# A change to a kernel

A Trainium2 kernel in Tile for eight cores. Each change is traced through the code before it is run; then its result is given, and at the end why.

## The inputs

From the reference program:

~~~python
kernel_name = 'mk_prb_d2_jaxref_r8_e7b4b1'
~~~

The reference program's inputs, by name, type and shape, before any split over the cores:

~~~text
L0_attn_x: bfloat16 [4, 1024, 128]
L0_attn_ln1_w: bfloat16 [128]
L0_attn_ln1_b: bfloat16 [128]
L0_attn_Wqk: bfloat16 [32, 128]
L0_attn_bqk: bfloat16 [32]
L0_attn_Wv: bfloat16 [256, 128]
L0_attn_bv: bfloat16 [256]
L0_attn_Wg: bfloat16 [256, 128]
L0_attn_bg: bfloat16 [256]
L0_attn_Wo: bfloat16 [128, 256]
L0_attn_bo: bfloat16 [128]
L0_attn_ln2_w: bfloat16 [128]
L0_attn_ln2_b: bfloat16 [128]
L0_attn_gamma: bfloat16 [4, 32]
L0_attn_beta: bfloat16 [4, 32]
L0_attn_pos_emb: bfloat16 [65]
L0_ffn_centroids: bfloat16 [64, 128]
L0_ffn_expert_biases: bfloat16 [64]
L0_ffn_Ws_up: bfloat16 [128, 64]
L0_ffn_Ws_down: bfloat16 [64, 128]
L0_ffn_W_up: bfloat16 [64, 128, 64]
L0_ffn_W_down: bfloat16 [64, 64, 128]
L1_attn_Wv: bfloat16 [128, 128]
L1_attn_bv: bfloat16 [128]
L1_attn_Wo: bfloat16 [128, 128]
L1_attn_bo: bfloat16 [128]
L1_ffn_gate_w: bfloat16 [8, 128]
L1_ffn_gate_b: bfloat16 [8]
L1_ffn_w0: bfloat16 [8, 256, 128]
L1_ffn_b0: bfloat16 [8, 256]
L1_ffn_w1: bfloat16 [8, 256, 128]
L1_ffn_b1: bfloat16 [8, 256]
L1_ffn_w2: bfloat16 [8, 128, 256]
L1_ffn_b2: bfloat16 [8, 128]
~~~

## The kernel

This version passes the check below. Parts that the changes do not touch are left out, as marked.

~~~python
from contextlib import ExitStack
import numpy as np
import ml_dtypes
from concourse import mybir, bass
from concourse.libnrt import PhysicalAddress, get_dma_mask_from_physical, logical_to_physical_core_id
BF = mybir.dt.bfloat16
HF = mybir.dt.float16
F32 = mybir.dt.float32
ACT = mybir.ActivationFunctionType
ALU = mybir.AluOpType
AX = mybir.AxisListType
EPS = 1e-5
# ... lines 13 to 26 left out
def _consts():
    c = np.zeros((128, 128 * 3 + 127), np.float32)
    c[:, 0:128] = np.eye(128)
    for m in range(128):
        h, d = divmod(m, 32)
# ... lines 32 to 55 left out
def kernel(tc, ins, outs):
    nc = tc.nc
    V, S, T, P = nc.vector, nc.scalar, nc.tensor, nc.gpsimd
    sp = nc.sync
# ... lines 60 to 62 left out
    H2 = range(2)
    EN = mybir.EngineType
    with tc.sbuf_pool(name="per", bufs=1) as per, tc.psum_pool(name="ps", bufs=2) as ps, ExitStack() as stp, ExitStack() as st0, ExitStack() as st1, ExitStack() as st2:
        l0 = st0.enter_context(tc.sbuf_pool(name="l0", bufs=1))
        pools = {"wk": l0, "sb": l0, "px": stp.enter_context(tc.psum_pool(name="px0", bufs=2))}
        def big(name, shape=(128, 2, 512), dt=F32):
            return pools["px"].tile(list(shape), dt, name=name, tag="big", bufs=2)
        def unit(name, shape=(128, 512), dt=F32):
            return pools["px"].tile(list(shape), dt, name=name, tag="unit", bufs=2)
        def tq32(name):
            return pools["px"].tile([128, 512], F32, name=name, tag="tq", bufs=2)
        def tp32(name):
            return ps.tile([128, 512], F32, name=name, tag="tp", bufs=2)
        def tpbf(name, shape, dt=BF):
            return ps.tile(shape, dt, name=name, tag="tp", bufs=2)
        def acc(name, shape=(128, 512)):
            return ps.tile(list(shape), F32, name=name, tag="acc", bufs=2)
        def keep(name, shape, dt=BF, bufs=1):
            return per.tile(list(shape), dt, name=name, bufs=bufs)
        def sb(name, shape, dt=BF):
            return pools["sb"].tile(list(shape), dt, name=name)
        def wkt(shape, dt, name, bufs=2):
            return pools["wk"].tile(list(shape), dt, name=name, bufs=bufs)
# ... lines 86 to 89 left out
        kvr = keep("kvr", [64, 256], HF)
        xall = keep("xall", [128, 2, 512])
        wup = sb("wup", [128, 64, 64])
# ... lines 93 to 97 left out
        sp.dma_start(out=x_sb[:].rearrange("p (s u) d -> p s u d", s=2), in_=ins["L0_attn_x"][0, :, :].rearrange("(s p u) d -> p s u d", s=2, u=2))
        cent = sb("cent", [64, 128])
        S.dma_start(out=cent[:], in_=ins["L0_ffn_centroids"][:, :])
        wupm = sb("wupm", [128, 8, 64])
        sp.dma_start(out=wupm[:], in_=ins["L0_ffn_W_up"][:, :, :].rearrange("e d f -> d e f"))
        eb = sb("eb", [128, 64])
        S.dma_start(out=eb[:], in_=ins["L0_ffn_expert_biases"][:].unsqueeze(0).to_broadcast([128, 64]))
        S.preload_act_table_set("silu_and_others")
        cst = keep("cst", [128, 128 * 3 + 127])
        sp.dma_start(out=cst[:], in_=cst_d[:, :])
        ident, perm, bsel = cst[:, 0:128], cst[:, 128:256], cst[:, 256:384]
        vrow = sb("vrow", [7, 128])
        S.dma_start(out=vrow[0:1, :], in_=ins["L0_attn_ln1_w"][:].unsqueeze(0))
        S.dma_start(out=vrow[1:2, :], in_=ins["L0_attn_ln1_b"][:].unsqueeze(0))
        S.dma_start(out=vrow[2:3, :], in_=ins["L0_attn_gamma"][:, :].rearrange("h d -> (h d)").unsqueeze(0))
        S.dma_start(out=vrow[3:4, :], in_=ins["L0_attn_beta"][:, :].rearrange("h d -> (h d)").unsqueeze(0))
        S.dma_start(out=vrow[4:6, :], in_=ins["L0_attn_bg"][:].rearrange("(c p) -> c p", c=2))
        S.dma_start(out=vrow[6:7, :].rearrange("p (a b) -> p a b", a=4), in_=ins["L0_attn_bqk"][:].unsqueeze(0).unsqueeze(1).to_broadcast([1, 4, 32]))
        wdnm = sb("wdnm", [128, 4, 128])
        wqkn = sb("wqkn", [32, 128])
        sp.dma_start(out=wqkn[:], in_=ins["L0_attn_Wqk"][:, :])
        wvn = sb("wvn", [128, 2, 128])
        sp.dma_start(out=wvn[:], in_=ins["L0_attn_Wv"][:, :].rearrange("(c p) d -> p c d", c=2))
        wgn = sb("wgn", [128, 2, 128])
        sp.dma_start(out=wgn[:], in_=ins["L0_attn_Wg"][:, :].rearrange("(c p) d -> p c d", c=2))
        pe_col = sb("pe_col", [33, 1])
        sp.dma_start(out=pe_col[:], in_=ins["L0_attn_pos_emb"][0:33].unsqueeze(1))
        rows = keep("rows", [128, 736])
        P.memset(rows[:].bitcast(mybir.dt.uint32), 0)
        sp.dma_start(out=rows[0:1, 32:288], in_=ins["L0_attn_bv"][:].unsqueeze(0))
        sp.dma_start(out=wdnm[:], in_=ins["L0_ffn_W_down"][:, :, :].rearrange("e f d -> (e f) d").rearrange("(k p) d -> p k d", p=128))
        rope = sb("rope", [128, 2, 512], HF)
        pid = sp.partition_id()
        sp.dma_start(out=rope[:], in_=rope_d[bass.ds((pid % 2) * 128, 128), :].rearrange("p (a n) -> p a n", a=2))
        wsu = sb("wsu", [128, 64])
        sp.dma_start(out=wsu[:], in_=ins["L0_ffn_Ws_up"][:, :])
        wsd = sb("wsd", [64, 128])
        sp.dma_start(out=wsd[:], in_=ins["L0_ffn_Ws_down"][:, :])
        won = sb("won", [128, 256])
        sp.dma_start(out=won[:], in_=ins["L0_attn_Wo"][:, :])
        sp.dma_start(out=rows[0:1, 608:736], in_=ins["L0_attn_ln2_b"][:].unsqueeze(0))
        wn = sb("wn", [128, 6, 128])
        ln2w = sb("ln2w", [128, 128])
        ld = {}
        sp.dma_start(out=wn[:, 2:4, :], in_=ins["L1_ffn_w1"][0, :, :].rearrange("(c p) d -> p c d", c=2))
        sp.dma_start(out=wn[:, 0:2, :], in_=ins["L1_ffn_w0"][0, :, :].rearrange("(c p) d -> p c d", c=2))
        sp.dma_start(out=wn[:, 4:6, :], in_=ins["L1_ffn_w2"][0, :, :].rearrange("d (c p) -> d c p", c=2))
        sp.dma_start(out=ln2w[:], in_=ins["L0_attn_ln2_w"][:].unsqueeze(0).to_broadcast([128, 128]))
        sp.dma_start(out=rows[0:1, 288:416], in_=ins["L0_attn_bo"][:].unsqueeze(0))
        def late_loads():
            ld["gb1"] = keep("gb1", [128, 8])
            sp.dma_start(out=ld["gb1"][:], in_=ins["L1_ffn_gate_b"][:].unsqueeze(0).to_broadcast([128, 8]))
            ld["gwn"] = sb("gwn", [8, 128])
            sp.dma_start(out=ld["gwn"][:], in_=ins["L1_ffn_gate_w"][:, :])
            ld["b01n"] = sb("b01n", [32, 128])
            sp.dma_start(out=ld["b01n"][0:16, :], in_=ins["L1_ffn_b0"][:, :].rearrange("e (c p) -> (e c) p", c=2))
            sp.dma_start(out=ld["b01n"][16:32, :], in_=ins["L1_ffn_b1"][:, :].rearrange("e (c p) -> (e c) p", c=2))
            ld["wv1n"] = sb("wv1n", [64, 128])
            sp.dma_start(out=ld["wv1n"][:], in_=ins["L1_attn_Wv"][:, :])
            ld["b2n"] = keep("b2n", [8, 128])
            sp.dma_start(out=ld["b2n"][:], in_=ins["L1_ffn_b2"][:, :])
            ld["bvb"] = keep("bvb", [128, 64])
            sp.dma_start(out=ld["bvb"][:], in_=ins["L1_attn_bv"][:].unsqueeze(0).to_broadcast([128, 64]))
            sp.dma_start(out=rows[0:1, 416:480], in_=ins["L1_attn_bv"][:].unsqueeze(0))
            sp.dma_start(out=rows[0:1, 480:608], in_=ins["L1_attn_bo"][:].unsqueeze(0))
            ld["wo1n"] = keep("wo1n", [128, 128])
            sp.dma_start(out=ld["wo1n"][:], in_=ins["L1_attn_Wo"][:, :])
# ... lines 165 to 167 left out
        P.memset(evw[:, 1024:2048], 0)
        mhalf = keep("mhalf", [128, 8], F32)
        P.memset(mhalf[:], -0.5)
        ones = keep("ones", [128, 512])
        P.memset(ones[:], 1.0)
        btab = sb("btab", [128, 128])
        P.memset(btab[:], -1e30)
        kvx = sb("kvx", [64, 256], HF)
        P.memset(kvx[:], 0.0)
        cc = st2.enter_context(tc.collective(replica_groups=GROUP, shared_outs=[kvr[:], xall[:], ev[:], wup[:], wdn[:]] + [w[:] for w in wl1], sems=8))
# ... lines 178 to 185 left out
        def spread(dst, src, sem):
            return cc.remote_dma_broadcast_einops(dst, src, remote_sem=cc.sems[sem], repeat="R p f -> S p R f")
        def transp(dst, src):
            T.transpose(dst, src, (idh[:] if src.dtype == HF else ident)[0:src.shape[0], 0:src.shape[0]])
        def ln_stats(src3, name, n=4):
            st = keep("st_" + name, [128, n, 6], F32)
            mv = keep("mv_" + name, [128, n, 2], F32)
            for t in range(n):
                V.bn_stats(st[:, t, :], src3[:, t, :])
            for t in range(n):
                V.bn_aggr(mv[:, t, :], st[:, t, :])
            return mv
        def rstd_of(mv, name, n=4):
            ve = keep("ve_" + name, [128, n], F32)
            V.tensor_scalar(ve[:], mv[:, :, 1], 1.0, EPS, ALU.mult, ALU.add)
            rs = keep("rs_" + name, [128, n], F32)
            P.tensor_tensor(rs[:], ve[:], mhalf[:, 0:n], ALU.pow)
            return rs
        mv0 = ln_stats(x_sb, "l0", 4)
        rs0 = rstd_of(mv0, "l0", n=4)
        ve0b = sb("ve0b", [128, 4], F32)
        V.tensor_scalar(ve0b[:], mv0[:, :, 1], 1.0 + EPS, EPS * EPS, ALU.mult, ALU.add)
        rs0b = sb("rs0b", [128, 4], F32)
        P.tensor_tensor(rs0b[:], ve0b[:], mhalf[:, 0:4], ALU.pow)
        n_up = spread(wup[:].rearrange("p (r e) f -> p r (e f)", r=8), wupm[:].rearrange("p e f -> p (e f)"), 3)
        idf = keep("idf", [128, 128], F32)
        V.tensor_copy(idf[:], ident)
        idh = keep("idh", [128, 128], HF)
        V.tensor_copy(idh[:], ident)
        def warm(n):
            dm = unit("dm")
            for _ in range(n):
                T.matmul(dm[:], warmt[:, 0:128], warmt[:], start=True, stop=True)
        pw = tpbf("pw0", [128, 8, 128])
        warm(7)
        transp(pw[:, 0, 0:64], cent[:])
# ... lines 222 to 229 stand in the diff
        pts = [acc("pt_xn0"), acc("pt_xn1")]
        for t in range(4):
            V.tensor_scalar(xn32[:, t, :], x_sb[:, t, :], mv0[:, t, 0:1], rs0[:, t:t + 1], ALU.subtract, ALU.mult)
            T.transpose(pts[t // 2][:, 128 * (t % 2):128 * (t % 2) + 128], xn32[:, t, :], idf[:])
# ... lines 234 to 239 stand in the diff
            if t == 1:
                cc.wait_inc(cc.sems[3], n_up, acquire=[wup[:]])
        n_dn = spread(wdn[:].rearrange("p (r e) f -> p r (e f)", r=8), wdnm[:].rearrange("p e f -> p (e f)"), 4)
        warm(3)
# ... lines 244 to 285 stand in the diff
            eng.tensor_tensor(hws[k][:], hss[k][:], cwb[h, q // 4][:, 4 * (q % 4):4 * (q % 4) + 4, :], ALU.mult)
        def down(k):
            h, q = divmod(k, 8)
            for j in range(4):
# ... lines 290 to 296 stand in the diff
        msk, wsel, wsum, wrec = r2([128, 2, 64], F32, "msk"), r2([128, 2, 64], F32, "wsel"), r2([128, 2], F32, "wsum"), r2([128, 2], F32, "wrec")
        cw, cwT = r2([128, 2, 64], HF, "cw"), r2([128, 256], HF, "cwT")
        for h in H2:
            P.memset(cwT[h][64:128, :], 0.0)
        vcol = sb("vcol", [128, 7], F32)
        wqkT = sb("wqkT", [128, 4, 32])
        x1T = sb("x1T", [128, 512], HF)
        wvgT = sb("wvgT", [128, 4, 128])
        wvT, wgT = wvgT[:, 0:2, :], wvgT[:, 2:4, :]
        vr = sb("vr", [1, 127])
        toe = nc.dram_tensor("toe", [64, 127], BF)
        toe_view = toe[:, :].rearrange("a b -> (a b)")[63:63 + 64 * 126].rearrange("(i j) -> i j", j=126)[:, 0:64]
# ... lines 309 to 316 stand in the diff
        pw1 = tpbf("pw1", [128, 6, 128])
        transp(pw1[:, 5, 0:7], vrow[:])
        transp(pw1[:, 4, 0:32], wqkn[:])
        for c in H2:
# ... lines 321 to 333 stand in the diff
        for t in H2:
            for h in H2:
                V.match_replace(repl[h][:, t, :], top8[h][:, t, :], biased[h][:, t, :], -3.0e38)
        for h in H2:
            V.tensor_tensor(msk[h][:], repl[h][:], biased[h][:], ALU.not_equal)
        for h in H2:
            V.scalar_tensor_tensor(wsel[h][:], th[h][:], 1.0, msk[h][:], ALU.add, ALU.mult)
        for h in H2:
            V.reduce_sum(wsum[h][:], wsel[h][:], AX.X)
        for h in H2:
            V.tensor_scalar(wsum[h][:], wsum[h][:], 2e-8, None, ALU.add)
        for h in H2:
# ... lines 346 to 364 stand in the diff
            cwb[h, q] = wkt([128, 16, 256], HF, "cwb", bufs=3)
            for a in H2:
                src = cw_d[h][:, :].rearrange("(k a) n -> a k n", a=2)[a:a + 1, 16 * q:16 * q + 16, :].to_broadcast([64, 16, 256])
                sp.dma_start(out=cwb[h, q][64 * a:64 * a + 64, :, :], in_=src)
        cw_load(0, 1)
        for a in H2:
            sp.dma_start(out=btab[64 * a:64 * a + 64, 64 * a:64 * a + 64], in_=toe_view)
        cw_load(1, 0)
        cw_load(1, 1)
        late_loads()
        b2n, bvb, gb1 = ld["b2n"], ld["bvb"], ld["gb1"]
        hh = sb("hh", [128, 512], HF)
        vtok = sb("vtok", [128, 4, 256], HF)
        r1 = sb("r1", [128, 512], HF)
        r2_ = sb("r2_", [128, 512], HF)
# ... lines 380 to 392 stand in the diff
            T.matmul(phs[:], perm, hh[:], start=True, stop=True)
            P.tensor_tensor(r1[:], hh[:], rope[:, 0, :], ALU.mult)
            st["phs"] = phs
        def g_rope():
# ... lines 397 to 407 stand in the diff
            for b in range(4):
                T.matmul(psq[:, 128 * b:128 * b + 128], rb[0:32, 128 * b:128 * b + 128], ra[0:32, 128 * b:128 * b + 128], start=False, stop=True, skip_group_check=True)
# ... lines 410 to 428 stand in the diff
            for c in H2:
                transp(pw[:, c, :], won[:, 128 * c:128 * c + 128])
            woT = sb("woT", [128, 2, 128])
            S.copy(woT[:], pw[:])
            st["woT"] = woT
        kvs = sb("kvs", [64, 256], HF)
        og = sb("og", [128, 2, 512], HF)
        def g_out(c):
            if c == 0:
# ... lines 438 to 444 stand in the diff
        def g_proj():
            woT = st["woT"]
            pyt = tp32("py")
            py = pyt[:].rearrange("p (t d) -> p t d", t=4)
            for t in range(4):
                for c in range(2):
                    T.matmul(py[:, t, :], og[:, c, 256 * (t // 2):256 * (t // 2) + 256].rearrange("e (p u) -> e u p", u=2)[:, t % 2, :], woT[:, c, :], start=(c == 0), stop=False)
                T.matmul(py[:, t, :], ones[:, 0:128], rows[:, 288:416], start=False, stop=True)
            mvy = ln_stats(py, "y")
            st["rsy"] = rstd_of(mvy, "y")
            for t in range(4):
                V.scalar_tensor_tensor(ylw[:, t, :], py[:, t, :], mvy[:, t, 0:1], ln2w[:], ALU.subtract, ALU.mult)
        x1 = keep("x1", [128, 4, 128], F32)
        xb32 = keep("xb32", [128, 4, 128], F32)
        xbT = keep("xbT", [128, 512])
        xbT32 = keep("xbT32", [128, 512], F32)
        gbc = [keep("gbc%d" % h, [128, 8, 256]) for h in H2]
        wgT8 = keep("wgT8", [8, 512])
        wg_d = [nc.dram_tensor("wg_d%d" % h, [8, 256], BF) for h in H2]
        bcol = keep("bcol", [128, 32], F32)
        gwT = keep("gwT", [128, 8], F32)
        wvT1 = keep("wvT1", [128, 64])
        wvp = keep("wvp", [128, 8, 32])
        bvp = keep("bvp", [1, 8, 32])
        bvc = keep("bvc", [128, 2], F32)
        wop = keep("wop", [128, 16, 4, 32])
        woT1 = keep("woT1", [128, 16, 128])
        vaug = keep("vaug", [128, 8, 8, 32])
        wm = [sb("wm%d" % k, [128, 2, 128]) for k in range(3)]
        n_w = {}
        def w_prep(k):
            pw = tpbf("pwl", [128, 2, 128])
            for j in H2:
                transp(pw[:, j, :], wn[:, 2 * k + j, :])
            S.copy(wm[k][:], pw[:])
            n_w[k] = spread(wl1[k][:].rearrange("p e j h -> p e (j h)"), wm[k][:].rearrange("p j h -> p (j h)"), 5 + k)
        def w_wait(k):
            cc.wait_inc(cc.sems[5 + k], n_w[k], acquire=[wl1[k][:]])
        def l1_small(ld):
            pw = tpbf("pw2", [128, 8, 128])
            transp(pw[:, 0, 0:32], ld["b01n"][:])
            transp(pw[:, 1, 0:8], ld["gwn"][:])
            transp(pw[:, 2, 0:64], ld["wv1n"][:])
# ... lines 488 to 490 left out
        def l1_pool(ld):
            P.memset(bvp[:], 0.0)
            P.tensor_copy(bvp[:, :, 0:8], rows[0:1, 416:480].rearrange("p (h j) -> p h j", j=8))
            P.memset(wvp[:], 0.0)
            P.tensor_copy(wvp[:, :, 0:8], wvT1[:].rearrange("p (h j) -> p h j", j=8))
            P.memset(vaug[:].rearrange("p a b c -> p (a b c)").bitcast(mybir.dt.uint32), 0)
            P.memset(vaug[:, :, :, 8:9], 1.0)
        def l1_pool2(ld):
            P.memset(wop[:].rearrange("p a b c -> p (a b c)").bitcast(mybir.dt.uint32), 0)
            P.tensor_copy(wop[:, :, :, 0:8], ld["wo1n"][:].rearrange("p (q j) -> p q j", j=8).unsqueeze(2).to_broadcast([128, 16, 4, 8]))
        def l1_bias():
            pbv = tp32("pbv")
            for s in H2:
                T.matmul(pbv[:, s:s + 1], bvp[:, 4 * s:4 * s + 4, :].rearrange("p a b -> p (a b)"), ones[0:1, 0:1], start=True, stop=True)
            V.tensor_copy(bvc[:], pbv[:, 0:2])
        def wo_prep(hlf):
            pw = tpbf("pw3", [128, 8, 128])
            for j in range(8):
                transp(pw[:, j, :], wop[:, 8 * hlf + j, :, :].rearrange("p a b -> p (a b)"))
            V.tensor_copy(woT1[:, 8 * hlf:8 * hlf + 8, :], pw[:])
        def l1_norm_a(h):
            for t in H2:
                V.scalar_tensor_tensor(x1[:, 2 * h + t, :], ylw[:, 2 * h + t, :], st["rsy"][:, 2 * h + t:2 * h + t + 1], yffs[h][:, t, :], ALU.mult, ALU.add)
            mv1 = ln_stats(x1[:, 2 * h:2 * h + 2, :], "l1%d" % h, 2)
            st["mv1"], st["rs1"] = mv1, rstd_of(mv1, "l1%d" % h, n=2)
        def l1_norm_b(h):
            mv1, rs1 = st["mv1"], st["rs1"]
            pt = tp32("pt_xb")
            for t in H2:
                V.tensor_scalar(xb32[:, 2 * h + t, :], x1[:, 2 * h + t, :], mv1[:, t, 0:1], rs1[:, t:t + 1], ALU.subtract, ALU.mult)
                T.transpose(pt[:, 128 * t:128 * t + 128], xb32[:, 2 * h + t, :], idf[:])
            S.copy(xbT[:, 256 * h:256 * h + 256], pt[:, 0:256])
            V.tensor_copy(xbT32[:, 256 * h:256 * h + 256], pt[:, 0:256])
        def l1_router(h, gb1):
# ... lines 525 to 529 left out
            V.tensor_tensor(lg[:], lgv, gb1[:].unsqueeze(1).to_broadcast([128, 2, 8]), ALU.add)
# ... lines 531 to 536 left out
            S.activation(dt_[:], df[:], ACT.Tanh, scale=0.5)
            m1 = keep("m1%d" % h, [128, 2, 8], F32)
            V.tensor_tensor(m1[:], lg[:], srt[:, :, 0:1].to_broadcast([128, 2, 8]), ALU.is_equal)
            m2 = keep("m2%d" % h, [128, 2, 8], F32)
            V.tensor_tensor(m2[:], lg[:], srt[:, :, 1:2].to_broadcast([128, 2, 8]), ALU.is_ge)
            wlo = keep("wlo%d" % h, [128, 2, 1], F32)
            V.tensor_scalar(wlo[:], dt_[:], -0.5, 0.5, ALU.mult, ALU.add)
            V.tensor_tensor(m1[:], m1[:], dt_[:].to_broadcast([128, 2, 8]), ALU.mult)
            V.tensor_tensor(m2[:], m2[:], wlo[:].to_broadcast([128, 2, 8]), ALU.mult)
            wg8 = keep("wg8%d" % h, [128, 2, 8])
            V.tensor_tensor(wg8[:], m1[:], m2[:], ALU.add)
            pt = tpbf("pt_wg", [8, 256])
            for t in H2:
                transp(pt[:, 128 * t:128 * t + 128], wg8[:, t, :])
            V.tensor_copy(wgT8[:, 256 * h:256 * h + 256], pt[:])
            sp.dma_start(out=wg_d[h][:, :], in_=wgT8[:, 256 * h:256 * h + 256])
            sp.dma_start(out=gbc[h][:], in_=wg_d[h][:, :].unsqueeze(0).to_broadcast([128, 8, 256]))
        g1s, g2s, ats, p0s = {}, {}, {}, {}
        def f_up(n):
            h, q = divmod(n, 4)
            xs = xbT[:, 256 * h:256 * h + 256]
            g1s[n] = keep("g1", [128, 4, 256], bufs=6)
            for i in H2:
                ph1 = unit("ph1", (128, 2, 256))
                for j in H2:
                    T.matmul(ph1[:, j, :], w1T[:, 2 * q + i, j, :], xs, start=True, stop=True)
                for j in H2:
                    m = 2 * i + j
                    S.activation(g1s[n][:, m, :], ph1[:, j, :], ACT.Silu, bias=bcol[:, 16 + 4 * q + m:17 + 4 * q + m])
        def f_gate(n):
            h, q = divmod(n, 4)
            g2s[n] = keep("g2", [128, 4, 256], bufs=3)
            eng = V if n in (0, 3, 6) else P
            eng.tensor_tensor(g2s[n][:].rearrange("p (e c) n -> p e c n", c=2), g1s[n][:].rearrange("p (e c) n -> p e c n", c=2),
                              gbc[h][:, 2 * q:2 * q + 2, :].unsqueeze(2).to_broadcast([128, 2, 2, 256]), ALU.mult)
        def f_lin(n):
            h, q = divmod(n, 4)
            xs = xbT[:, 256 * h:256 * h + 256]
            ats[n] = keep("at", [128, 4, 256], bufs=3)
            for i in H2:
# ... lines 577 to 579 left out
                for j in (2 * i, 2 * i + 1):
                    V.scalar_tensor_tensor(ats[n][:, j, :], ph0[:, 256 * (j % 2):256 * (j % 2) + 256], bcol[:, 4 * q + j:4 * q + j + 1], g2s[n][:, j, :], ALU.add, ALU.mult)
        def f_init():
            y1 = acc("y1", (128, 4, 128))
            for t in range(4):
                T.matmul(y1[:, t, :], ones[:, 0:128], rows[:, 480:608], start=(t == 0), stop=False, skip_group_check=True)
            st["y1"] = y1
        def f_bias(h):
            for t in H2:
                T.matmul(st["y1"][:, 2 * h + t, :], wgT8[:, 256 * h + 128 * t:256 * h + 128 * t + 128], b2n[:], start=False, stop=False, skip_group_check=True)
        def f_down(n):
            h, q = divmod(n, 4)
            for j in range(4):
                for t in range(2):
                    T.matmul(st["y1"][:, 2 * h + t, :], ats[n][:, j, 128 * t:128 * t + 128], w2T[:, 2 * q + j // 2, j % 2, :],
                             start=False, stop=(q == 3 and j == 3), skip_group_check=True)
        pT = keep("pT", [128, 2, 2, 512])
        def heads(s, hf, eng):
            pp = tp32("pp")
            T.matmul(pp[:], wvp[:, 4 * s:4 * s + 4, :].rearrange("p a b -> p (a b)"), xall[:, hf, :], start=True, stop=True)
            if eng is S:
                S.activation(pT[:, s, hf, :], pp[:], ACT.Identity, bias=bvc[:, s:s + 1])
            else:
                V.tensor_scalar(pT[:, s, hf, :], pp[:], bvc[:, s:s + 1], None, ALU.add)
        def values(hf):
            pvt = tp32("pvt")
            pv4 = pvt[:, 0:256].rearrange("p (k n) -> p k n", k=4)
            for t in range(4):
# ... lines 608 to 688 stand in the diff
        w_wait(0)
        w_wait(2)
        l1_norm_b(1)
        for arm in tc.SwitchCoreId([EN.Pool], n=512):
            r = arm.logical % 8
            _, pa, m = _peer(arm, r ^ 1)
            cc.remote_dma(xall[:, r % 2, :], xbT[:], remote_sem=cc.sems[1], pid=pa.pnc, routing_id=pa.rid, dma_engine_mask=m)
            P.tensor_copy(xall[:, r % 2, :], xbT[:])
            cc.wait_inc(cc.sems[1], bin(m).count("1"), acquire=[xall[:]])
        f_gate(0)
        f_up(4)
        l1_router(1, gb1)
        f_gate(1)
        f_lin(0)
        f_up(5)
        f_gate(2)
        f_down(0)
        f_lin(1)
        heads(0, 0, V)
        heads(0, 1, V)
        f_gate(3)
        f_up(6)
        values(0)
        values(1)
        f_down(1)
        f_lin(2)
        f_gate(4)
        f_up(7)
# ... lines 717 to 722 left out
        def f_done():
            f_down(7)
            V.tensor_tensor(base[:], st["y1"][:], x1[:], ALU.add)
        pre = S.preload_act_table_set("natural_log_exp_and_others")
        st0.close()
        stp.close()
        pools["px"] = stp.enter_context(tc.psum_pool(name="px1", bufs=2, reuse_waits="tile"))
        l1 = st0.enter_context(tc.sbuf_pool(name="l1", bufs=1, reuse_waits="tile"))
# ... lines 731 to 745 left out
        def scores(step, u):
# ... lines 747 to 750 left out
            for (i, j0, n) in chunks[ci]:
                for g in (2 * u, 2 * u + 1):
                    T.matmul(sc[:, g % 2, off:off + 128 * n], pTs[32 * g:32 * g + 32, 128 * i:128 * i + 128],
                             pTs[32 * g:32 * g + 32, 128 * j0:128 * (j0 + n)], start=True, stop=True, tile_position=(32 * g, 0),
                             skip_group_check=True)
                off += 128 * n
            S.activation(Es[s][:, 2 * u:2 * u + 2, ci, :], sc[:], ACT.Exp, scale=sc_inv)
        avs = {}
        def av_of(s):
            if s not in avs:
                avs[s] = [acc("av0"), acc("av1")]
            return avs[s]
        def av_direct(s, ci):
            av = av_of(s)
            off = 0
            for (i, j0, n) in chunks[ci]:
                j = j0
                while j < j0 + n:
                    je = min(j0 + n, 4 if j < 4 else 8)
                    o = off + 128 * (j - j0)
                    for g in range(4):
                        T.matmul(av[j // 4][32 * g:32 * g + 32, 128 * (j % 4):128 * (j % 4) + 128 * (je - j)],
                                 vaug[:, i, 4 * s + g, :], Es[s][:, g, ci, o:o + 128 * (je - j)],
                                 start=(i == 0), stop=(i == 7), tile_position=(0, 32 * g), skip_group_check=True)
                    j = je
                off += 128 * n
        def flip(s, grp):
            ptt = tpbf("ptt", [128, 2, 4, 128])
            for r, (i, j) in enumerate(grp):
                cj, off = where[(i, j)]
                for g in range(4):
                    transp(ptt[:, r, g, :], Es[s][:, g, cj, off:off + 128])
            ET = wkt([128, 2, 4, 128], BF, "ET", bufs=8)
            V.tensor_copy(ET[:, 0:len(grp)], ptt[:, 0:len(grp)])
            return ET
        def av_flip(s, grp, ET):
            av = av_of(s)
            for r, (i, j) in enumerate(grp):
                for g in range(4):
                    T.matmul(av[i // 4][32 * g:32 * g + 32, 128 * (i % 4):128 * (i % 4) + 128],
                             vaug[:, j, 4 * s + g, :], ET[:, r, g, :], start=False, stop=(j == 7), tile_position=(0, 32 * g), skip_group_check=True)
        osbs = {}
        def norm_a(s):
            for hf in range(2):
                osbs[s, hf] = wkt([128, 512], BF, "osb")
                if s == 0 or hf == 1:
                    V.tensor_scalar(osbs[s, hf][:], av_of(s)[hf][:], SHRINK, None, ALU.mult)
                else:
                    S.mul(osbs[s, hf][:], av_of(s)[hf][:], SHRINK)
        def norm_b(s):
            for hf in range(2):
# ... lines 802 to 804 left out
                lns = wkt([128, 512], F32, "lns")
                S.activation(lns[:], pss[:], ACT.Ln)
                rc = wkt([128, 512], BF, "rc")
                S.activation(rc[:], lns[:], ACT.Exp, scale=-1.0)
                for u in range(2):
                    V.tensor_tensor(onrm[:, s, u, :, hf, :, :].rearrange("p x s2 y -> p s2 y x"),
                                    osb.rearrange("p (s2 u y x) -> p u s2 y x", s2=2, u=2, y=8)[:, u],
                                    rc[:].rearrange("p (s2 u y x) -> p u s2 y x", s2=2, u=2, y=8)[:, u], ALU.mult)
        flag = {}
        def guard_a():
            flag["sq"] = wkt([128, 64, 8], F32, "sq", bufs=1)
            va = vaug[:].rearrange("p k h j -> p (k h) j")[:, :, 0:8]
            P.tensor_tensor(flag["sq"][:], va, va, ALU.mult)
        def guard_b():
            n2 = wkt([128, 64], F32, "n2", bufs=1)
            V.reduce_sum(n2[:], flag["sq"][:], AX.X)
            flag["nm"] = wkt([128, 1], F32, "nm", bufs=1)
# ... lines 822 to 825 left out
        def guard_d():
            gm = wkt([1, 1], F32, "gm", bufs=1)
            V.reduce_max(gm[:], flag["pm"][0:1, 0:128], AX.X)
            flag["gi"] = wkt([1, 1], mybir.dt.int32, "gi", bufs=1)
# ... lines 830 to 832 left out
        def exact_attention():
            osf = wkt([128, 2, 1024], BF, "osf", bufs=1)
            with tc.For_i(0, 1024, 128) as q0:
                for s in range(2):
                    pTs = pT[:, s, :, :].rearrange("p a b -> p (a b)")
                    qt = wkt([128, 128], BF, "qt")
                    V.tensor_copy(qt[:], pTs[:, bass.ds(q0, 128)])
                    avx = acc("avx")
                    for g in range(4):
                        sc = big("scx")
                        for k in range(2):
                            T.matmul(sc[:, k, :], qt[32 * g:32 * g + 32, :], pTs[32 * g:32 * g + 32, 512 * k:512 * k + 512],
                                     start=True, stop=True, tile_position=(32 * g, 0), skip_group_check=True)
                        scf = sc[:].rearrange("p a b -> p (a b)")
                        mx = wkt([128, 1], F32, "mx")
                        V.reduce_max(mx[:], scf, AX.X)
                        V.tensor_scalar(mx[:], mx[:], -sc_inv, None, ALU.mult)
                        Ex = wkt([128, 1024], BF, "Ex")
                        S.activation(Ex[:], scf, ACT.Exp, scale=sc_inv, bias=mx[:])
                        px = tpbf("px", [128, 8, 128])
                        for k in range(8):
                            transp(px[:, k, :], Ex[:, 128 * k:128 * k + 128])
                        Ext = wkt([128, 8, 128], BF, "Ext")
                        V.tensor_copy(Ext[:], px[:])
                        for k in range(8):
                            T.matmul(avx[32 * g:32 * g + 32, 0:128], vaug[:, k, 4 * s + g, :], Ext[:, k, :], start=(k == 0), stop=(k == 7),
                                     tile_position=(0, 32 * g), skip_group_check=True)
# ... lines 860 to 870 left out
        l1_pool2(ld)
        fresh, avq = [], []
        slot = 0
# ... lines 874 to 920 left out
        for qi in range(16):
            w0, u = qi // 2, qi % 2
            for g in range(4):
                T.matmul(pw_[g // 2][:, g % 2, 0:128], woT1[32 * g:32 * g + 8, qi, :],
                         onv[32 * g:32 * g + 8, :, u, :, w0, :], start=(qi == 0), stop=(qi == 15), tile_position=(32 * g, 0),
                         skip_group_check=True)
        yT = sb("yT", [128, 4, 4, 32])
        for k in range(2):
            dst = yT[:, :, 2 * k:2 * k + 2, :].rearrange("e t g w -> e g t w")
            src = pw_[k][:, :, 0:128].rearrange("e g (t w) -> e g t w", t=4)
            if k == 0:
                S.copy(dst, src)
# ... lines 933 to 935 left out
        for t in range(4):
            transp(pf[:, t, :], yT[:, t, :, :].rearrange("e g w -> e (g w)"))
# ... lines 938 to 951 left out
        sp.dma_start(out=out[:, :, :].rearrange("b (h p u) d -> p (b h) (u d)", h=4, u=2), in_=ev[:].rearrange("p r (s f) -> p (r s) f", s=2))
~~~

## The check

Each version is built for the chip and then run in the instruction-level simulator with its race detector on. The run must end, and the outputs must be finite and agree with the reference within bounds. A version can fail by a data race, a semaphore race, a deadlock, NaN or inf, wrong values, a read of memory that it has not written, or a refusal by the build. The simulator fills memory that was never written with NaN and refuses most reads of bytes that still belong to an earlier tile. Tile gives a tile its slot at its first write; tiles of one tag take their slots in the order in which the code first writes them, while other ready work may be reordered; a deadlock over slots is found when the kernel is built.

## Change 1, to the kernel above

~~~diff
--- before.py
+++ after.py
@@ -222,8 +222,6 @@
         warm(3)
         centT = sb("centT", [128, 64], F32)
         V.tensor_copy(centT[:], pw[:, 0, 0:64])
-        sel = sb("sel", [128, 32, 64])
-        S.copy(sel[:], ident[:, 0:32].unsqueeze(2).to_broadcast([128, 32, 64]))
         xn32 = sb("xn32", [128, 4, 128], F32)
         xnT32 = sb("xnT32", [128, 512], F32)
         xnT = sb("xnT", [128, 512], HF)
@@ -234,6 +232,8 @@
         for h in H2:
             V.tensor_copy(xnT32[:, 256 * h:256 * h + 256], pts[h][:, 0:256])
             S.copy(xnT[:, 256 * h:256 * h + 256], pts[h][:, 0:256])
+        sel = sb("sel", [128, 32, 64])
+        V.tensor_copy(sel[:], ident[:, 0:32].unsqueeze(2).to_broadcast([128, 32, 64]))
         xh = sb("xh", [128, 4, 128], HF)
         for t in range(4):
             P.tensor_scalar(xh[:, t, :], x_sb[:, t, :], mv0[:, t, 0:1], rs0b[:, t:t + 1], ALU.subtract, ALU.mult)
@@ -244,42 +244,53 @@
         affs = [acc("aff%d" % h, (128, 2, 64)) for h in H2]
         for t in range(4):
             T.matmul(affs[t // 2][:, t % 2, :], xnT32[:, 128 * t:128 * t + 128], centT[:], start=True, stop=True)
-        yffs, hss, hws = {}, {}, {}
+        yffs, hss, hws, st = {}, {}, {}, {}
         cwb = {}
         cw_d = [nc.dram_tensor("cw_d%d" % h, [64, 256], HF) for h in H2]
         def shared_up(h):
-            yffs[h] = acc("yff%d" % h, (128, 2, 128))
             psh = tp32("psh")
             T.matmul(psh[0:64, 0:256], wsu[:], xnT[:, 256 * h:256 * h + 256], start=True, stop=True)
-            hsh = wkt([64, 256], HF, "hsh")
-            S.activation(hsh[:], psh[0:64, 0:256], ACT.Silu)
-            return hsh
-        def shared_down(h, hsh):
+            st["psh"] = psh
+        def shared_act(h):
+            st["hsh"] = wkt([64, 256], HF, "hsh")
+            S.activation(st["hsh"][:], st["psh"][0:64, 0:256], ACT.Silu)
+        def shared_down(h):
+            hsh = st["hsh"]
+            yffs[h] = acc("yff%d" % h, (128, 2, 128))
             for t in range(2):
                 T.matmul(yffs[h][:, t, :], ident, x_sb[:, 2 * h + t, :], start=(t == 0), stop=False, skip_group_check=True)
                 T.matmul(yffs[h][:, t, :], ones[:, 0:128], rows[:, 608:736], start=False, stop=False, skip_group_check=True)
                 T.matmul(yffs[h][:, t, :], hsh[:, 128 * t:128 * t + 128], wsd[:], start=False, stop=False, skip_group_check=True)
-        def up(k, i):
+        pus = {}
+        def U(k, n=2):
+            for i in ((0, 1) if n == 2 else (n,)):
+                h, q = divmod(k, 8)
+                pus[k, i] = unit("pu", (128, 2, 256))
+                for j in H2:
+                    kk = 4 * q + 2 * i + j
+                    T.matmul(pus[k, i][:, j, :], wup[:, 2 * kk:2 * kk + 2, :].rearrange("p a b -> p (a b)"), xnT[:, 256 * h:256 * h + 256], start=True, stop=True)
+        def H(k, n=2):
+            for i in ((0, 1) if n == 2 else (n,)):
+                if i == 0:
+                    hss[k] = wkt([128, 4, 256], HF, "hs", bufs=8)
+                S.activation(hss[k][:, 2 * i:2 * i + 2, :].rearrange("p a b -> p (a b)"), pus[k, i][:].rearrange("p a b -> p (a b)"), ACT.Silu)
+        def UH(k):
+            for i in H2:
+                U(k, i)
+                H(k, i)
+        pcs = {}
+        def PC(k):
             h, q = divmod(k, 8)
-            pu = unit("pu", (128, 2, 256))
-            for j in H2:
-                kk = 4 * q + 2 * i + j
-                T.matmul(pu[:, j, :], wup[:, 2 * kk:2 * kk + 2, :].rearrange("p a b -> p (a b)"), xnT[:, 256 * h:256 * h + 256], start=True, stop=True)
-            if i == 0:
-                hss[k] = wkt([128, 4, 256], HF, "hs", bufs=8)
-            S.activation(hss[k][:, 2 * i:2 * i + 2, :].rearrange("p a b -> p (a b)"), pu[:].rearrange("p a b -> p (a b)"), ACT.Silu)
-        def ups(k):
-            up(k, 0)
-            up(k, 1)
-        def mul_ps(k):
-            h, q = divmod(k, 8)
-            hws[k] = wkt([128, 4, 256], HF, "hw", bufs=4)
             for i in H2:
                 pc = tq32("pc")
                 for j in H2:
                     kk = 4 * q + 2 * i + j
                     T.matmul(pc[:, 256 * j:256 * j + 256], sel[:, 2 * kk:2 * kk + 2, :].rearrange("p a b -> p (a b)"), cwT[h][:], start=True, stop=True)
-                V.tensor_tensor(hws[k][:, 2 * i:2 * i + 2, :], hss[k][:, 2 * i:2 * i + 2, :], pc[:].rearrange("p (a b) -> p a b", a=2), ALU.mult)
+                pcs[k, i] = pc
+        def M(k):
+            hws[k] = wkt([128, 4, 256], HF, "hw", bufs=4)
+            for i in H2:
+                V.tensor_tensor(hws[k][:, 2 * i:2 * i + 2, :], hss[k][:, 2 * i:2 * i + 2, :], pcs[k, i][:].rearrange("p (a b) -> p a b", a=2), ALU.mult)
         def mul(k, eng):
             h, q = divmod(k, 8)
             hws[k] = wkt([128, 4, 256], HF, "hw", bufs=4)
@@ -290,7 +301,6 @@
                 kk = 4 * q + j
                 for t in range(2):
                     T.matmul(yffs[h][:, t, :], hws[k][:, j, 128 * t:128 * t + 128], wdn[:, kk, :], start=False, stop=(kk == 31), skip_group_check=True)
-        st = {}
         def r2(shape, dt, name):
             return [wkt(shape, dt, name) for h in H2]
         biased, th, top8, repl = r2([128, 2, 64], F32, "biased"), r2([128, 2, 64], F32, "th"), r2([128, 2, 8], F32, "top8"), r2([128, 2, 64], F32, "repl")
@@ -309,8 +319,11 @@
         for h in H2:
             V.tensor_tensor(biased[h][:], affs[h][:], eb[:].unsqueeze(1).to_broadcast([128, 2, 64]), ALU.add)
             S.activation(th[h][:], affs[h][:], ACT.Tanh, scale=0.5)
-        ups(0)
-        up(1, 0)
+        U(0)
+        H(0, 0)
+        U(1, 0)
+        H(0, 1)
+        H(1, 0)
         pxh = tpbf("pt_xh", [128, 512], HF)
         for t in range(4):
             transp(pxh[:, 128 * t:128 * t + 128], xh[:, t, :])
@@ -321,13 +334,15 @@
             transp(pw1[:, c, :], wvn[:, c, :])
         for c in H2:
             transp(pw1[:, 2 + c, :], wgn[:, c, :])
-        up(1, 1)
+        U(1, 1)
+        H(1, 1)
         S.copy(vcol[:], pw1[:, 5, 0:7])
         S.copy(wqkT[:], pw1[:, 4, 0:32].unsqueeze(1).to_broadcast([128, 4, 32]))
         S.activation(x1T[:].rearrange("d (s p u) -> d s u p", s=2, u=2), pxh[:].rearrange("d (s u p) -> d s u p", s=2, u=2),
                      ACT.Identity, scale=vcol[:, 0:1], bias=vcol[:, 1:2])
         S.copy(wvgT[:], pw1[:, 0:4, :])
-        ups(2)
+        U(2)
+        H(2)
         for t in H2:
             for h in H2:
                 V.max(top8[h][:, t, :], biased[h][:, t, :])
@@ -346,19 +361,19 @@
             V.reciprocal(wrec[h][:], wsum[h][:])
         for h in H2:
             V.tensor_tensor(cw[h][:], wsel[h][:], wrec[h][:].unsqueeze(2).to_broadcast([128, 2, 64]), ALU.mult)
-        pcw = ps.tile([64, 512], HF, name="pt_cw", tag="acc", bufs=2)
-        for h in H2:
-            for t in H2:
-                transp(pcw[:, 256 * h + 128 * t:256 * h + 128 * t + 128], cw[h][:, t, :])
-        for h in H2:
-            V.tensor_copy(cwT[h][0:64, :], pcw[:, 256 * h:256 * h + 256])
-            sp.dma_start(out=cw_d[h][:, :], in_=cwT[h][0:64, :])
         pb = tp32("pb")
         T.matmul(pb[0:1, 0:127], pe_col[:], cst[0:33, 384:511], start=True, stop=True)
         pq = tp32("pq")
         T.matmul(pq[:], wqkT[:].rearrange("p a b -> p (a b)"), x1T[:], start=True, stop=True)
         qk = sb("qk", [128, 512], HF)
         S.activation(qk[:], pq[:], ACT.Silu, bias=vcol[:, 6:7])
+        pcw = ps.tile([64, 512], HF, name="pt_cw", tag="acc", bufs=2)
+        for h in H2:
+            for t in H2:
+                transp(pcw[:, 256 * h + 128 * t:256 * h + 128 * t + 128], cw[h][:, t, :])
+        for h in H2:
+            V.tensor_copy(cwT[h][0:64, :], pcw[:, 256 * h:256 * h + 256])
+            sp.dma_start(out=cw_d[h][:, :], in_=cwT[h][0:64, :])
         V.tensor_copy(vr[:], pb[0:1, 0:127])
         sp.dma_start(out=toe[:, :].unsqueeze(0), in_=vr[:].unsqueeze(1).to_broadcast([1, 64, 127]))
         def cw_load(h, q):
@@ -380,13 +395,12 @@
         ra = sb("ra", [64, 512], HF)
         rb = sb("rb", [64, 512], HF)
         gate = sb("gate", [128, 2, 512], HF)
-        def g_v():
-            for i in H2:
-                pv = unit("pv", (128, 2, 256))
-                for b in H2:
-                    T.matmul(pv[:, b, :], x1T[:, 256 * i + 128 * b:256 * i + 128 * b + 128], wvT.rearrange("p a b -> p (a b)"), start=True, stop=False)
-                    T.matmul(pv[:, b, :], ones[:, 0:128], rows[:, 32:288], start=False, stop=True)
-                S.activation(vtok[:, 2 * i:2 * i + 2, :].rearrange("p a b -> p (a b)"), pv[:].rearrange("p a b -> p (a b)"), ACT.Silu)
+        def PV(i):
+            pv = unit("pv", (128, 2, 256))
+            for b in H2:
+                T.matmul(pv[:, b, :], x1T[:, 256 * i + 128 * b:256 * i + 128 * b + 128], wvT.rearrange("p a b -> p (a b)"), start=True, stop=False)
+                T.matmul(pv[:, b, :], ones[:, 0:128], rows[:, 32:288], start=False, stop=True)
+            S.activation(vtok[:, 2 * i:2 * i + 2, :].rearrange("p a b -> p (a b)"), pv[:].rearrange("p a b -> p (a b)"), ACT.Silu)
         def g_hh():
             V.tensor_scalar(hh[:], qk[:], vcol[:, 2:3], vcol[:, 3:4], ALU.mult, ALU.add)
             phs = tp32("phs")
@@ -397,11 +411,10 @@
             V.tensor_tensor(r2_[:], st["phs"][:], rope[:, 1, :], ALU.mult)
             V.tensor_tensor(ra[:], r1[0:64, :], r2_[0:64, :], ALU.add)
             V.tensor_tensor(rb[:], r1[64:128, :], r2_[64:128, :], ALU.add)
-        def g_gate():
-            for c in range(2):
-                pg = unit("pg")
-                T.matmul(pg[:], wgT[:, c, :], x1T[:], start=True, stop=True)
-                S.activation(gate[:, c, :], pg[:], ACT.Silu, bias=vcol[:, 4 + c:5 + c])
+        def g_gate(c):
+            pg = unit("pg")
+            T.matmul(pg[:], wgT[:, c, :], x1T[:], start=True, stop=True)
+            S.activation(gate[:, c, :], pg[:], ACT.Silu, bias=vcol[:, 4 + c:5 + c])
         def g_quad():
             psq = tp32("psq")
             T.matmul(psq[:], ident, btab[:].unsqueeze(1).to_broadcast([128, 4, 128]), start=True, stop=False, skip_group_check=True)
@@ -410,19 +423,22 @@
             pt = tpbf("pt_lk", [128, 4, 32], HF)
             for b in range(4):
                 T.transpose(pt[:, b, :], rb[32:64, 128 * b:128 * b + 128], idh[32:64, 32:64], tile_position=(32, 0))
-            lktok = sb("lktok", [128, 4, 32], HF)
-            S.mul(lktok[:], pt[:], 1.0 / 16.0)
-            att2 = sb("att2", [128, 4, 128], HF)
-            psv = psq[:].rearrange("p (a b) -> p a b", a=4)
-            att = sb("att", [128, 4, 128], F32)
-            S.activation(att[:], psv, ACT.Relu)
-            V.tensor_tensor(att2[:], psv, att[:], ALU.mult)
-            st["lktok"], st["att2"] = lktok, att2
+            st["psq"], st["plk"] = psq, pt
+        lktok = sb("lktok", [128, 4, 32], HF)
+        att = sb("att", [128, 4, 128], F32)
+        att2 = sb("att2", [128, 4, 128], HF)
+        def g_quad_act():
+            S.mul(lktok[:], st["plk"][:], 1.0 / 16.0)
+            S.activation(att[:], st["psq"][:].rearrange("p (a b) -> p a b", a=4), ACT.Relu)
+        def g_att2():
+            V.tensor_tensor(att2[:], st["psq"][:].rearrange("p (a b) -> p a b", a=4), att[:], ALU.mult)
         def g_kv():
             pkv = tp32("pkv")
             for b in range(4):
-                T.matmul(pkv[32:64, 0:256], st["lktok"][:, b, :], vtok[:, b, :], start=(b == 0), stop=(b == 3), tile_position=(0, 32))
-            S.copy(kvx[32:64, :], pkv[32:64, 0:256])
+                T.matmul(pkv[32:64, 0:256], lktok[:, b, :], vtok[:, b, :], start=(b == 0), stop=(b == 3), tile_position=(0, 32))
+            st["pkv"] = pkv
+        def g_kvx():
+            S.copy(kvx[32:64, :], st["pkv"][32:64, 0:256])
             swap_send(kvr[:], kvx[:], 0)
         def g_wo():
             pw = tpbf("pwo", [128, 2, 128])
@@ -438,7 +454,7 @@
                 V.tensor_tensor(kvs[32:64, :], kvx[32:64, :], kvr[32:64, :], ALU.add)
             po = tp32("po")
             for b in range(4):
-                T.matmul(po[:, 128 * b:128 * b + 128], vtok[:, b, 128 * c:128 * c + 128], st["att2"][:, b, :], start=(b == 0), stop=False, skip_group_check=True)
+                T.matmul(po[:, 128 * b:128 * b + 128], vtok[:, b, 128 * c:128 * c + 128], att2[:, b, :], start=(b == 0), stop=False, skip_group_check=True)
             T.matmul(po[:], kvs[32:64, 128 * c:128 * c + 128], ra[32:64, :], start=False, stop=True, skip_group_check=True, tile_position=(32, 0))
             V.tensor_tensor(og[:, c, :], po[:], gate[:, c, :], ALU.mult)
         ylw = sb("ylw", [128, 4, 128], F32)
@@ -608,81 +624,101 @@
                 T.matmul(pv4[:, t, :], xall[:, hf, 128 * t:128 * t + 128], wvT1[:], start=True, stop=True)
             V.tensor_tensor(vaug[:, 4 * hf:4 * hf + 4, :, 0:8], pv4.rearrange("p k (h j) -> p k h j", j=8),
                             bvb[:].rearrange("p (h j) -> p h j", j=8).unsqueeze(1).to_broadcast([128, 4, 8, 8]), ALU.add)
-        mul_ps(0)
-        ups(3)
+        PC(0)
+        U(3, 0)
+        M(0)
+        H(3, 0)
+        U(3, 1)
+        H(3, 1)
         g_hh()
-        mul_ps(1)
-        g_v()
+        PC(1)
+        PV(0)
+        PV(1)
+        M(1)
         g_rope()
-        hsh = shared_up(0)
-        ups(4)
-        mul_ps(2)
+        UH(4)
+        PC(2)
+        M(2)
+        g_gate(0)
+        g_gate(1)
+        shared_up(0)
+        shared_act(0)
+        PC(3)
+        UH(5)
         g_quad()
-        shared_down(0, hsh)
-        ups(5)
+        U(6, 0)
+        M(3)
+        H(6, 0)
+        g_quad_act()
+        U(6, 1)
+        H(6, 1)
+        g_att2()
+        mul(5, P)
+        U(7, 0)
+        g_kv()
+        H(7, 0)
+        g_kvx()
         cc.wait_inc(cc.sems[4], n_dn, acquire=[wdn[:]])
-        g_kv()
+        shared_down(0)
+        U(7, 1)
+        H(7, 1)
+        mul(4, V)
         down(0)
-        mul_ps(3)
-        g_gate()
+        UH(8)
+        mul(6, V)
         down(1)
-        ups(6)
         g_wo()
-        mul(4, V)
-        mul(5, P)
         down(2)
-        ups(7)
+        UH(9)
+        mul(7, V)
+        down(3)
         w_prep(1)
-        mul(6, V)
-        down(3)
-        ups(8)
+        UH(10)
         swap_wait(kvr[:], 0)
-        mul(7, V)
-        hsh = shared_up(1)
+        mul(8, P)
         down(4)
+        shared_up(1)
+        shared_act(1)
+        down(5)
+        g_out(0)
+        UH(11)
+        g_out(1)
+        down(6)
+        shared_down(1)
         w_prep(0)
-        ups(9)
-        g_out(0)
-        g_out(1)
-        mul(8, P)
-        down(6)
-        shared_down(1, hsh)
+        mul(9, V)
+        down(7)
+        UH(12)
+        g_proj()
+        mul(10, V)
         w_prep(2)
-        ups(10)
-        down(5)
-        down(7)
-        g_proj()
+        down(9)
+        UH(13)
         l1_small(ld)
-        mul(9, V)
-        ups(11)
-        down(9)
+        l1_norm_a(0)
         down(8)
-        mul(10, V)
-        l1_norm_a(0)
         mul(11, P)
-        ups(12)
+        mul(12, V)
+        UH(14)
+        l1_norm_b(0)
         down(10)
-        mul(12, V)
-        l1_norm_b(0)
-        ups(13)
         mul(13, V)
         down(12)
-        ups(14)
+        UH(15)
         l1_router(0, gb1)
+        w_wait(1)
         mul(14, V)
-        w_wait(1)
+        down(11)
         f_init()
-        down(11)
-        ups(15)
-        l1_pool(ld)
+        f_up(0)
         down(13)
         mul(15, V)
-        f_up(0)
+        f_up(1)
+        l1_pool(ld)
         down(14)
+        f_up(2)
         l1_bias()
-        f_up(1)
         down(15)
-        f_up(2)
         f_up(3)
         l1_norm_a(1)
         f_bias(0)
~~~

### Trace

1. The hunks, in order.
 - `sel` is now written by `V.tensor_copy`, after the `xnT32`/`xnT` copies.
 - `st` is created earlier. `shared_up` splits into up, act and down (tag `tp`, tile `hsh`). `up`/`ups` become `U`/`H`/`UH` (tags `unit`, `hs`), and `mul_ps` becomes `PC`/`M` (tags `tq`, `hw`).
 - The opening calls interleave `U` and `H`. `pcw` (tag `acc`) moves behind `pb`, `pq` and `qk`.
 - `g_v` becomes `PV(i)` and `g_gate` takes `c`. `g_quad` and `g_kv` split their ScalarE and VectorE parts off, with `psq`, `plk` and `pkv` passed through `st`.
 - The main sequence is reordered, including `mul`, `down`, `shared_down`, `l1_pool` and the wait on `cc.sems[4]`.

2. `sel`. `V.tensor_copy(sel[:], ident[:, 0:32]...)` reads `cst` in SBUF, and both operands are bf16 in SBUF on 128 partitions, which is legal for VectorE. The first reader is `PC(0)`, issued much later, and a tracked dependency follows the tile. Closed.

3. Names. `st` exists before `shared_up` stores `st["psh"]`. `st["hsh"]` is set by `shared_act(0)` before `shared_down(0)`, and by `shared_act(1)` before `shared_down(1)`; act 1 is called after `shared_down(0)`, so the key is not overwritten early. `st["psq"]`/`st["plk"]` are set in `g_quad`, before `g_quad_act` and `g_att2`. `st["pkv"]` precedes `g_kvx`. `pcs[k, i]` and `pus[k, i]` are filled before their readers. `att2` and `lktok` are now plain closures, written before `g_out(0)` and `g_kv`. Closed.

4. Tag `unit`, two slots. At the opening: `U(0)` takes both, `H(0, 0)` frees one, `U(1, 0)` takes it, `H(0, 1)` and `H(1, 0)` free both. Middle: `U(6, 0)`, `H(6, 0)`, `U(6, 1)`, `H(6, 1)`. `PV`, `g_gate` and `UH` each end with their own ACTIVATE. Every third tile has an earlier release in the code. Closed.

5. Tag `tq`, two slots. `PC(0)` fills both and `M(0)` reads both before `PC(1)`; `M(1)` precedes `PC(2)`, `M(2)` precedes `PC(3)`, and `M(3)` comes last. Each VectorE multiply has one PSUM input, `pcs`, and one SBUF input, `hss`; the Trainium skill's PSUM page allows at most one PSUM tensor input. `att2` likewise reads `psq` from PSUM and `att` from SBUF. Closed.

6. Tag `tp`, two slots. Order from `pt_xh` to `pwo`: `pt_xh`, `pw1`, `pb`, `pq`, `phs`, `psh`, `psq`, `pt_lk`, `pkv`, `pwo`. `pb` and `pq` follow the `x1T` and `wvgT` activations that free the first two. `phs` needs `pb` or `pq` freed; the `vr` copy, which frees `pb`, is behind the `cwT` copies; those need `pcw` transposes and `cw`, none of which need `phs`. `psh` follows `qk`, `psq` follows `r2_`, `pt_lk` follows `shared_act(0)`, `pkv` follows `g_att2`, `pwo` follows `lktok` and `g_kvx`. No circle.

7. Tag `acc`. Order: `pt_xn0`, `pt_xn1`, `aff0`, `aff1`, `pcw`, `yff0`, `yff1`, `y1`. `yff0` is first written in `shared_down(0)`, after `aff0`/`aff1` were read by `biased` and `th`. `yff1` needs `pcw`, read by the `cwT` copies. `y1` in `f_init` needs `yff0`, last read in `l1_norm_a(0)`, which stands earlier. Accumulation: only the first matmul of `yffs[h]` has `start=True`, and `down(0)` and `down(8)` follow their own `shared_down`. `kk == 31` falls in `down(7)` and `down(15)`, the last of each half. Closed.

8. Tag `hs`, eight slots. `H(8, 0)` needs one slot freed, as by `M(0)`; each later tile needs one release more, as by `M(1)` to `M(3)`, `mul(5, P)`, `mul(4, V)`, `mul(6, V)` and `mul(7, V)`; all stand earlier in the code. Closed.

9. Tag `hw`, four slots. First writes come as 0, 1, 2, 3, 5, 4, 6, 7, 8 and so on. The fifth, `mul(5, P)`, needs `down(0)`, issued later in the code. The sixth, `mul(4, V)`, needs `down(1)`; `mul(6, V)` needs `down(2)`; `mul(7, V)` needs `down(3)`. Do these close a circle? `down(0)` to `down(3)` read `hw` 0 to 3, from `M(0)` to `M(3)`, all issued before. On TensorE, `U(8)`, `U(9)` and `g_wo` stand between them; these need only ScalarE to free slots. No edge from a `down` returns to VectorE work behind a blocked `mul`.

10. GpSimd. `mul(5, P)` precedes `swap_send` and `cc.wait_inc(cc.sems[4], n_dn, acquire=[wdn[:]])`, and `down(0)` reads `wdn`. If the wait sat behind `mul(5, P)` on a strict Pool queue, that would be a circle. A tile gets its slot at its first write, though, and same-tag first writes keep code order; the wait and the send use no `hw` tile and are ready, so they may be placed ahead. Data alone makes no cycle: wait, `down(0)`, release, `mul(5, P)`. The definition of `swap_send` is left out; whether it fences the schedule cannot be read. This stays the risk.

11. The later `hw` tiles. `mul(8, P)` needs `down(4)` or `down(5)`, whose inputs exist by then. `mul(9, V)` follows both, `mul(10, V)` follows `down(6)`, `mul(11, P)` follows `down(7)`, `mul(12, V)` follows `down(9)` and `down(8)`, `mul(15, V)` follows `down(11)`. Closed.

12. Cross-core. `n_up` and `n_dn` sends are untouched; every core sends its `kvx` before waiting, and `swap_wait` precedes `g_out(0)`. `w_prep` order 1, 0, 2 is unchanged, and `w_wait(1)` stands before `f_up(0)`. No count changes.

13. Tail. `l1_pool` follows `f_up(1)`, yet precedes `l1_bias`, which reads `bvp`, and `heads`, which reads `wvp`. `l1_small` precedes `f_up(0)` and `l1_pool`. `l1_norm_a(0)` follows `g_proj` and `down(7)`. Closed.

14. No wrong value, unwritten read or new sharing follows from the steps. The riskiest new access is the `hw` write of `mul(5, P)` before `down(0)`; it is carried by the wait on `wdn` being ready and independent of that slot. The forecast is a pass, with a build-time slot deadlock as the main alternative.

Verdict before the run: it passes the check (chance of passing: 62 in 100).

### Result

The version deadlocked.

~~~text
concourse.bass_interp.DeadlockException: Deadlock detected!
Tile hw_542 (needed by I-543, InstTensorTensor from kernel.py::297) is waiting for a slot of tag 'hw' (without tag= or offset=, a tile's tag is its name) of pool 'l0' (bufs=4); all of that tag's slots are held by hw_436, hw_467, hw_488, hw_530.
If the tiles on a line above must be live at the same time, raise bufs= for their tag or give some of them another tag.
Core 0, ins I-555, BassTileSwitchBlock from kernel.py::179 deadlocked waiting for instruction I-543, InstTensorTensor from kernel.py::297 to start in instruction I-555
Core 0, ins I-1068, InstRemoteWaitInc from kernel.py::661 deadlocked waiting for instruction I-1048, InstRemoteDMAHostgenTriggerAnt from kernel.py::181 to start in instruction I-1068
Core 0, ins I-1068, InstRemoteWaitInc from kernel.py::661 deadlocked waiting for instruction I-746, InstRemoteDMAHostgenTriggerAnt from kernel.py::181 to start in instruction I-1068
~~~

## Trying a fix

Step 10 names this risk: I-543 is `mul(5, P)`, waiting for `hw_436`, which `down(0)` frees. The Pool switch I-555, likely `swap_send`, stays behind I-543. Wait I-1068 for `wdn` stays behind its sends I-1048 and I-746, and `down(0)` behind that wait. The multiply must follow the send.

~~~diff
--- before.py
+++ after.py
@@ -654,5 +654,4 @@
         H(6, 1)
         g_att2()
-        mul(5, P)
         U(7, 0)
         g_kv()
@@ -660,4 +659,5 @@
         g_kvx()
         cc.wait_inc(cc.sems[4], n_dn, acquire=[wdn[:]])
+        mul(5, P)
         shared_down(0)
         U(7, 1)
~~~

The switch, the send and the wait on `wdn` no longer have a blocked `hw` write before them, so `down(0)` can run and free the slot. First writes keep the order 5, 4, 6, 7, and no tile or count is added. `mul(4, V)`, `mul(6, V)` and `mul(7, V)` still stand before the `down` that frees their slot, but no switch stands between. The left-out `swap_wait` and a hidden space or race fault remain the risk. Chance of passing: 82 in 100.

The patched version passed the check.

The run confirms that placing `mul(5, P)` behind `g_kvx()` and the wait on `cc.sems[4]` ends the deadlock; the patched version was not run on a chip. One reading in the try was wrong: I-1048 and I-746 come from `kernel.py::181`, two lines below the switch at 179 and above `def spread`, so they are not the sends for `wdn` but, as far as the line numbers show, the sends inside the switch block. Lines 178 to 185, which would show this and the body of `swap_send`, are left out. The patch cures the fault for the check. It gives up the early GpSimd multiply, which stood before `U(7, 0)` and `g_kv()`. A fifth `hw` slot is another place to mend, untested and dependent on room in pool `l0`.

## Why change 1 failed

The rule comes from the message: a first write without a free slot also holds the per-core block ordered behind it. The circle closes because the declaration I-1068 (`kernel.py::661`, the `cc.wait_inc` on `cc.sems[4]`) is ordered behind the sends of line 181, and `down(0)`, which would free the slot, reads the `wdn` that it acquires. The kernel before the change was protected twice. Its `g_kv()`, with the send, stood before every `mul` call and before `down(0)`. Its first `hw` write beyond the four slots, in `mul(4, V)`, stood after `down(0)` and `down(1)`.

On a chip. The build stops while the instructions are being ordered, so no program exists and nothing reaches a chip.

The trace in hindsight. Step 10 went wrong. It asked the right question and dismissed it with "the wait and the send use no `hw` tile and are ready, so they may be placed ahead". That a send with no `hw` operand may pass `mul(5, P)` was assumed. It also weighed the wait as Pool queue work: `cc.wait_inc` by default executes nothing and holds no engine, and this core's later accesses of the acquired buffers wait for the count. While the build orders the instructions, its declaration still has a place behind the earlier sends, as the message shows. Step 14 repeats the error when it calls the wait on `wdn` ready and independent of that slot.

Step 9 found that the fifth `hw` write needs `down(0)`, later in the code, then closed with "No edge from a `down` returns to VectorE work behind a blocked `mul`". It looked at VectorE, while the fifth is on GpSimd. Its slot counts for `mul(4, V)`, `mul(6, V)` and `mul(7, V)` hold: the patched version leaves those calls ahead of the `down` that frees their slot, and it passes.

The printed order of `mul(5, P)`, `g_kvx()`, `down(0)` against `bufs=4` showed the fifth first write ahead of the first release.

To carry over. When a reordering moves a tile's first write ahead of the release of its tag's oldest slot, count the slots at that line and ask what in between, above all a per-core switch block, cannot be scheduled past the blocked write, and whether the release depends on it.
